# A change to a kernel

A Trainium2 kernel in Tile. Each change is traced through the code before it is run; then its result is given, and at the end why.

## The inputs

From the reference program:

~~~python
kernel_name = 'mk_conv_attn_hybrid_d4_conv_nchw128_1f9ecd'
~~~

The reference program's inputs, by name, type and shape:

~~~text
x: float32 [4, 128, 64, 64]
L0_conv_proj_w: float32 [128, 128]
L0_conv_in_proj_w: float32 [512, 128]
L0_conv_conv_w: float32 [256, 1, 4]
L0_conv_conv_b: float32 [256]
L0_conv_x_proj_w: float32 [40, 256]
L0_conv_dt_proj_w: float32 [256, 8]
L0_conv_dt_proj_b: float32 [256]
L0_conv_A_log: float32 [256, 16]
L0_conv_D: float32 [256]
L0_conv_out_proj_w: float32 [128, 256]
L1_conv_W_fc: float32 [128, 128]
L1_conv_b_fc: float32 [128]
L1_conv_gamma: float32 [128]
L1_conv_beta: float32 [128]
L2_attn_W: float32 [384, 128]
L2_attn_b: float32 [384]
L2_ffn_gate_w: float32 [64, 128]
L2_ffn_gate_b: float32 [64]
L2_ffn_weight1: float32 [64, 129, 512]
L2_ffn_weight2: float32 [64, 513, 128]
L3_attn_Wq: float32 [128, 128]
L3_attn_bq: float32 [128]
L3_attn_Wk: float32 [128, 128]
L3_attn_bk: float32 [128]
L3_attn_Wv: float32 [128, 128]
L3_attn_bv: float32 [128]
L3_ffn_gate_w: float32 [64, 128]
L3_ffn_gate_b: float32 [64]
L3_ffn_weight1: float32 [64, 129, 512]
L3_ffn_weight2: float32 [64, 513, 128]
~~~

## The kernel

This version passes the check below. Parts that the changes do not touch are left out, as marked.

~~~python
from contextlib import ExitStack
import concourse.bass as bass
import concourse.tile as tile
from concourse import mybir
from concourse._compat import with_exitstack
F32 = mybir.dt.float32
F16 = mybir.dt.float16
FP8 = mybir.dt.float8e4
AF = mybir.ActivationFunctionType
ALU = mybir.AluOpType
AX = mybir.AxisListType
PSUM = bass.MemoryType.PSUM
DRAM = bass.MemoryType.DRAM
P = 128
B = 4
C = 128
N = 4096
CH = 512
NCH = N // CH
NB = N // P
# ... lines 21 to 23 left out
def bc(ap, n):
    return ap.unsqueeze(1).to_broadcast([ap.shape[0], n, ap.shape[1]])
def bc_last(ap, n):
    return ap.unsqueeze(len(ap.shape)).to_broadcast([*ap.shape, n])
class Net:
    def __init__(self, tc, a):
        self.tc, self.nc, self.a = tc, tc.nc, a
    def setup(self, ctx):
        nc, tc, a = self.nc, self.tc, self.a
        k = ctx.enter_context(tc.tile_pool(name="const", bufs=1))
        cst = k.tile([P, 3 * P + 2], F32, tag="cst", name="cst")
        nc.sync.dma_start(cst, a["consts"])
        self.ident = cst[:, 0:P]
# ... lines 37 to 41 left out
        nc.vector.tensor_copy(self.sel.rearrange("p (i m) -> p i m", m=32), bc_last(self.ident[0:4, 0:4], 32))
        self.ones = k.tile([P, P], F32, tag="ones", name="ones")
        nc.vector.memset(self.ones, 1.0)
        self.eps = k.tile([P, 1], F32, tag="eps", name="eps")
        nc.vector.memset(self.eps, 1e-5)
        self.stats = k.tile([P, B, NCH, 6], F32, tag="stats", name="stats")
        self.bn = k.tile([P, 4], F32, tag="bn", name="bn")
        dram = ctx.enter_context(tc.tile_pool(name="dram", bufs=1, space=DRAM))
        self.x1 = [dram.tile([P, N], F32, tag=f"x1_{b}", name=f"x1_{b}") for b in range(B)]
        self.hg = [dram.tile([P, N], F32, tag=f"hg_{b}", name=f"hg_{b}") for b in range(B)]
    def transposed(self, psum, out, src):
        p, f = src.shape
        ps = psum.tile([P, CH], F32, tag="ps", name="ps_tr")
        self.nc.tensor.transpose(ps[:f, :p], src, self.ident[:p, :p])
        self.nc.vector.tensor_copy(out, ps[:f, :p])
    def layers01(self):
        nc, tc, a = self.nc, self.tc, self.a
        DS, DR, T = 16, 8, CH
        NT = N // T
# ... lines 61 to 68 stand in the diff
            bcp = ctx.enter_context(tc.tile_pool(name="l0bc", bufs=4))
# ... lines 70 to 80 stand in the diff
            dtT = wp.tile([DR, 2, P], F32, tag="dtT", name="dtT")
# ... lines 82 to 87 stand in the diff
            gb = wp.tile([P, 2], F32, tag="gb1", name="gb1")
            top = wp.tile([P, 1], F32, tag="top", name="top")
            with tc.tile_pool(name="l0t", bufs=2) as tp0:
                pw = tp0.tile([P, P], F32, tag="pw", name="pw", bufs=1)
                nc.sync.dma_start(pw, a["L0_conv_proj_w"])
                iw = tp0.tile([P, 4, P], F32, tag="iw", name="iw", bufs=1)
                nc.sync.dma_start(iw, a["L0_conv_in_proj_w"].rearrange("(k p) c -> p k c", p=P))
                xw = tp0.tile([40, 2 * P], F32, tag="xw", name="xw", bufs=1)
                nc.sync.dma_start(xw, a["L0_conv_x_proj_w"])
                dw = tp0.tile([P, 2, DR], F32, tag="dw", name="dw", bufs=1)
                nc.sync.dma_start(dw, a["L0_conv_dt_proj_w"].rearrange("(k p) r -> p k r", p=P))
                ow = tp0.tile([P, 2 * P], F32, tag="ow", name="ow", bufs=1)
                nc.sync.dma_start(ow, a["L0_conv_out_proj_w"])
                nc.scalar.dma_start(vec[:, :, 0:4], a["L0_conv_conv_w"].rearrange("(k p) j -> p k j", p=P))
                for i, n in enumerate(("conv_b", "dt_proj_b", "D")):
                    nc.scalar.dma_start(
                        vec[:, :, 4 + i : 5 + i], a[f"L0_conv_{n}"].rearrange("(k p) x -> p k x", p=P)
                    )
                nc.scalar.dma_start(A, a["L0_conv_A_log"].rearrange("(k p) n -> p k n", p=P))
# ... lines 107 to 112 stand in the diff
                        tT = tp0.tile([P, P], F32, tag="tT", name="tapwT")
                        self.transposed(ps, tT, t)
                        pp = ps.tile([P, CH], F32, tag="ps", name="ps_w")
                        nc.tensor.matmul(pp[:, :P], pw, tT, start=True, stop=True)
                        nc.vector.tensor_copy(wc[:, h, j, :], pp[:, :P])
                    tT = tp0.tile([P, P], F32, tag="tT", name="zwT")
                    self.transposed(ps, tT, iw[:, 2 + h, :])
                    pp = ps.tile([P, CH], F32, tag="ps", name="ps_w")
                    nc.tensor.matmul(pp[:, :P], pw, tT, start=True, stop=True)
                    nc.vector.tensor_copy(wz[:, h, :], pp[:, :P])
                    self.transposed(ps, xpT[:, h, :], xw[:, h * P : (h + 1) * P])
                    self.transposed(ps, dtT[:, h, :], dw[:, h, :])
# ... lines 125 to 133 left out
                nc.scalar.activation(t, wf, AF.Abs, accum_out=sw[:, 0:1])
                nc.scalar.activation(sw[:, 1:2], bcol, AF.Abs)
                nc.vector.scalar_tensor_tensor(top, sw[:, 0:1], 128.0, sw[:, 1:2], ALU.mult, ALU.add)
                nc.vector.tensor_scalar(top, top, 1.0 / TOP, 1e-30, ALU.mult, ALU.max)
                nc.vector.reciprocal(sw[:, 0:1], top)
                nc.vector.tensor_scalar(wf, wf, sw[:, 0:1], None, ALU.mult)
                self.transposed(ps, wT, wf)
                nc.vector.tensor_scalar(bcol, bcol, sw[:, 0:1], None, ALU.mult)
                t = tp0.tile([P, P], F32, tag="tT", name="diagb")
                nc.vector.tensor_scalar(t, self.ident, bcol, None, ALU.mult)
# ... lines 144 to 149 stand in the diff
                def load():
                    xt = s["xt"] = w2.tile([P, T + 3], F32, tag="xt", name="xt")
                    if c == 0:
                        nc.vector.memset(xt[:, 0:3], 0.0)
                        nc.sync.dma_start(xt[:, 3:], a["x"][b, :, 0:T])
                    else:
# ... lines 156 to 193 stand in the diff
                ap = bass.AP(
                    tensor=bcd.tensor, offset=bcd[n : n + 1, :].offset, ap=[[0, P], [DS * T, 2], [1, T]]
                )
                nc.sync.dma_start(bt, ap)
            def drive(s, n):
# ... lines 199 to 236 stand in the diff
                po = ps.tile([P, T], F32, tag="ps", name="ps_o")
                for h in range(2):
                    nc.tensor.matmul(po, opT[:, h, :], xc[:, h, :], start=h == 0, stop=h == 1)
                nc.vector.tensor_tensor(x1, po, s["xt"][:, 3:], ALU.add)
                nc.vector.bn_stats(self.stats[:, b, c, :], x1)
                nc.scalar.dma_start(self.x1[b][:, c * T : (c + 1) * T], x1)
            def layer0():
                todo = [before(b, c) for b in range(B) for c in range(NT)]
                for f in todo[0][1]:
# ... lines 246 to 251 stand in the diff
                for i in range(count):
                    k, n = divmod(i, DS)
                    if i + 2 < count:
                        rows(*at(i + 2))
# ... lines 256 to 278 stand in the diff
            nc.vector.memset(xs[:, :, 2 * P + 1 :], 0.0)
            es = wp.tile([P, NB, 2, P], F16, tag="es", name="es")
            ident8 = wp.tile([P, P], FP8, tag="ident8", name="ident8")
            nc.vector.tensor_copy(ident8, self.ident, saturate=False)
            rdeg = wp.tile([P, NB], F32, tag="rdeg", name="rdeg")
# ... lines 284 to 289 stand in the diff
                rstd = tp.tile([P, 1], F32, tag="rstd", name="rstd")
                nmr = tp.tile([P, 1], F32, tag="nmr", name="nmr")
                pg = ps.tile([P, CH], F32, tag="ps", name="ps_gm")
                nc.tensor.matmul(pg[:, :1], self.group, mv[:, 0:1], start=True, stop=True)
                nc.vector.tensor_copy(gm, pg[:, :1])
                nc.vector.tensor_tensor(nmr, mv[:, 0:1], gm, ALU.subtract)
                nc.vector.tensor_tensor(nmr, nmr, nmr, ALU.mult)
                nc.vector.tensor_tensor(nmr, nmr, mv[:, 1:2], ALU.add)
                pg = ps.tile([P, CH], F32, tag="ps", name="ps_gv")
                nc.tensor.matmul(pg[:, :1], self.group, nmr, start=True, stop=True)
                nc.scalar.activation(rstd, pg[:, :1], AF.Sqrt, bias=self.eps)
                nc.vector.reciprocal(rstd, rstd)
                nc.vector.scalar_tensor_tensor(nmr, gm, -1.0, rstd, ALU.mult, ALU.mult)
                xn = []
                for c in range(NCH):
                    x = wp.tile([P, CH], F32, tag=f"xn{c}", name="xn")
                    nc.sync.dma_start(x, self.x1[b][:, c * CH : (c + 1) * CH])
                    nc.scalar.activation(x, x, AF.Identity, scale=rstd, bias=nmr)
                    xn.append(x)
                def squares(c):
                    sq = tp.tile([P, CH], F32, tag="sq", name="sq")
                    nc.scalar.activation(sq, xn[c], AF.Square)
                    return sq
                def tokens(c):
                    sq = squares(c)
                    pc = ps.tile([P, CH], F32, tag="ps", name="ps_hc")
                    for v in range(4):
                        nc.tensor.matmul(
                            pc[:, v : v + 1], sq[:, v * P : (v + 1) * P], self.ones[:, 0:1], start=True, stop=True
                        )
                    nc.vector.tensor_scalar(hc[:, 4 * c : 4 * c + 4], pc[:, :4], 0.5, -HALF, ALU.mult, ALU.add)
                    pe = ps.tile([P, CH], F32, tag="ps", name="ps_e")
# ... lines 322 to 326 left out
                    nc.vector.tensor_tensor(xe, pe.rearrange("p (i c) -> p i c", c=P), bc(bfc, 4), ALU.add)
                    hi = xs[:, 4 * c : 4 * c + 4, 0:P]
                    nc.scalar.copy(hi, xe)
                    nc.gpsimd.tensor_tensor(xs[:, 4 * c : 4 * c + 4, P + 1 : 2 * P + 1], xe, hi, ALU.subtract)
                def row(c):
                    ph = ps.tile([P, CH], F32, tag="ps", name="ps_hb")
                    nc.tensor.matmul(ph, self.ones, squares(c), start=True, stop=True)
                    hb = tp.tile([P, CH], F32, tag="hb", name="hb")
                    nc.vector.tensor_scalar(hb, ph, 0.5, -HALF, ALU.mult, ALU.add)
                    return hb
                def compare(inc, hb, c, v):
                    pq = ps.tile([P, CH], F32, tag="ps", name="ps_g")
# ... lines 339 to 341 left out
                    nc.vector.scalar_tensor_tensor(
                        inc[:, v, :], pq, hc[:, v : v + 1], hb, ALU.subtract, ALU.is_gt, saturate=False
                    )
                def turn(inc, src, c, v):
                    pt = ps.tile([P, CH], F32, tag="ps", name="ps_t8")
                    for k in range(4):
                        nc.tensor.matmul(
                            pt[:, k * P : (k + 1) * P], src[:, k, v % 4 * P : (v % 4 + 1) * P], ident8,
                            start=True, stop=True,
# ... lines 351 to 357 stand in the diff
                            start=v == 0, stop=v == NB - 1,
                        )
                    nc.scalar.copy(ed[:, i, :], pe[:, : P + 1])
                    nc.vector.tensor_tensor(ed[:, i, :], pe[:, P + 1 : 2 * P + 2], ed[:, i, :], ALU.add)
                    if i == 3:
                        rd = rdeg[:, 4 * c : 4 * c + 4]
# ... lines 364 to 373 stand in the diff
                    if c >= 0:
                        inc = tp.tile([P, NB, CH], FP8, tag="inc", name="inc")
                        if c > 1:
                            d = ip.tile([P, NB, CH], FP8, tag=f"inc{c}", name=f"inc{c}")
                        panels[c] = d if c > 1 else inc
# ... lines 379 to 388 stand in the diff
                                src = tp.tile([P, 4, CH], FP8, tag="strip", name="strip")
                                nc.sync.dma_start(src, panels[q][:, 4 * c : 4 * c + 4, :])
# ... lines 391 to 413 stand in the diff
                    if c < NCH - 1:
                        ahead = diagonals(c + 1)
                    inc = panels[c]
                    if c > 1:
                        inc = tp.tile([P, NB, CH], FP8, tag="inc", name="inc_v")
                        for q in range(4):
                            nc.sync.dma_start(inc[:, 8 * q : 8 * q + 8, :], panels[c][:, 8 * q : 8 * q + 8, :])
                    pr = ps.tile([P, CH], F32, tag="ps", name="ps_r")
                    nc.tensor.matmul(pr, self.ones, dg.rearrange("p i v -> p (i v)"), start=True, stop=True)
# ... lines 423 to 429 stand in the diff
                                pv, es[:, e, k, :], inc[:, e, :],
                                start=e == 0 and k == 0, stop=e == NB - 1 and k == 1,
# ... lines 432 to 441 stand in the diff
            l0 = layer0()
            for _ in range(states + LAG):
                next(l0)
            for b in range(B):
                l1 = layer1(b)
                if b < B - 1:
                    done = 0
                    for k in range(states):
                        next(l0, None)
                        while done * states < work * (k + 1):
# ... lines 452 to 455 left out
            nc.vector.bn_aggr(bn[:, 2:4], stats.rearrange("p b c s -> p (b c s)"))
            nc.scalar.activation(bn[:, 0:1], bn[:, 3:4], AF.Sqrt, bias=self.eps)
            nc.vector.reciprocal(bn[:, 0:1], bn[:, 0:1])
            nc.vector.tensor_tensor(bn[:, 0:1], bn[:, 0:1], gb[:, 0:1], ALU.mult)
            nc.vector.tensor_tensor(bn[:, 1:2], bn[:, 2:3], bn[:, 0:1], ALU.mult)
            nc.vector.tensor_tensor(bn[:, 1:2], gb[:, 1:2], bn[:, 1:2], ALU.subtract)
    def layer1_end(self):
        nc = self.nc
        with self.tc.tile_pool(name="l1e", bufs=3) as tp, self.tc.tile_pool(
            name="l1eps", bufs=4, space=PSUM
        ) as ps:
            for b in range(B):
                for c in range(4):
                    sl = slice(c * 1024, (c + 1) * 1024)
                    o = tp.tile([P, 1024], F32, tag="o", name="o")
                    nc.scalar.dma_start(o, self.hg[b][:, sl])
                    x = tp.tile([P, 1024], F32, tag="x", name="x")
                    nc.sync.dma_start(x, self.x1[b][:, sl])
                    nc.scalar.activation(o, o, AF.Silu, scale=self.bn[:, 0:1], bias=self.bn[:, 1:2])
                    nc.gpsimd.tensor_tensor(x, x, o, ALU.add)
                    for h in range(2):
                        pt = ps.tile([P, 4, P], F32, tag="tr", name="ps_x")
                        for i in range(4):
                            k = 4 * h + i
                            nc.tensor.transpose(pt[:, i, :], x[:, k * P : (k + 1) * P], self.ident)
                        k = 8 * c + 4 * h
                        (nc.vector.tensor_copy if h else nc.scalar.copy)(self.X[:, b, k : k + 4, :], pt)
    def ln_stats(self, sp, b, j0, n):
        nc, X = self.nc, self.X
        st = sp.tile([P, n, 6], F32, tag="lnst", name="lnst")
        for j in range(n):
            nc.vector.bn_stats(st[:, j, :], X[:, b, j0 + j, :])
        nm = sp.tile([P, n], F32, tag="lnnm", name="lnnm")
        rs = sp.tile([P, n], F32, tag="lnrs", name="lnrs")
        d = sp.tile([P, n], F32, tag="lnd", name="lnd")
        nc.vector.tensor_tensor(nm, st[:, :, 1], st[:, :, 4], ALU.add)
        nc.vector.tensor_tensor(d, st[:, :, 1], st[:, :, 4], ALU.subtract)
        nc.vector.tensor_tensor(rs, st[:, :, 2], st[:, :, 5], ALU.add)
        nc.vector.scalar_tensor_tensor(d, d, C / 4.0, d, ALU.mult, ALU.mult)
        nc.vector.tensor_tensor(rs, rs, d, ALU.add)
        nc.vector.tensor_scalar(nm, nm, -0.5, None, ALU.mult)
        nc.scalar.activation(rs, rs, AF.Sqrt, bias=self.eps, scale=1.0 / C)
        nc.vector.reciprocal(rs, rs)
        return nm, rs
    def normed(self, z, b, j, nm, rs, i):
        self.nc.vector.tensor_scalar(
            z, self.X[:, b, j, :], nm[:, i : i + 1], rs[:, i : i + 1], ALU.add, ALU.mult
        )
    def attn2(self):
        nc, tc, a, X = self.nc, self.tc, self.a, self.X
        G = 4
        with ExitStack() as ctx:
            wp = ctx.enter_context(tc.tile_pool(name="a2w", bufs=1))
            sp = ctx.enter_context(tc.tile_pool(name="a2s", bufs=4))
            tp = ctx.enter_context(tc.tile_pool(name="a2t", bufs=3))
            ps = ctx.enter_context(tc.tile_pool(name="a2ps", bufs=3, space=PSUM))
            sps = ctx.enter_context(tc.tile_pool(name="a2n", bufs=1, space=PSUM))
            wT = wp.tile([P, 3, P], F32, tag="wT", name="wT2")
            w = wp.tile([P, 3, P], F32, tag="w", name="w2")
            nc.sync.dma_start(w, a["L2_attn_W"].rearrange("(k p) c -> p k c", p=P))
            pt = ps.tile([P, 3, P], F32, tag="tr", name="ps_w2")
            for k in range(3):
                nc.tensor.transpose(pt[:, k, :], w[:, k, :], self.ident)
            nc.vector.tensor_copy(wT, pt)
            bias = wp.tile([P, 3 * P], F32, tag="bias", name="bias2")
            nc.sync.dma_start(bias, a["L2_attn_b_row"].to_broadcast([P, 3 * P]))
            def project(b, g, nm, rs):
                zT = tp.tile([P, G, P], F32, tag="zT", name="zT2")
                pt = ps.tile([P, G, P], F32, tag="tr", name="ps_z2")
                for i in range(G):
                    j = G * g + i
                    z = sp.tile([P, P], F32, tag="z", name="z2")
                    self.normed(z, b, j, nm, rs, j % 16)
                    nc.tensor.transpose(pt[:, i, :], z, self.ident)
                nc.scalar.copy(zT, pt)
                qkv = tp.tile([P, G, 3 * P + 1], F32, tag=f"qkv{b % 2}", name="qkv")
                nc.gpsimd.memset(qkv[:, :, 3 * P :], 1.0)
                for i in range(G):
                    pq = ps.tile([P, 3 * P], F32, tag="qkv", name="ps_qkv")
                    nc.tensor.matmul(pq, zT[:, i, :], wT.rearrange("p k c -> p (k c)"), start=True, stop=True)
                    nc.vector.tensor_tensor(qkv[:, i, : 3 * P], pq, bias, ALU.add)
                qk = qkv[:, :, : 2 * P]
                ex = tp.tile([P, G, 2 * P], F32, tag="ex", name="ex")
                nc.scalar.activation(ex, qk, AF.Relu, scale=-1.0)
                nc.scalar.activation(ex, ex, AF.Exp, scale=-1.0)
                nc.vector.scalar_tensor_tensor(qk, qk, 0.0, ex, ALU.max, ALU.add)
                return qkv
            def turned(b, qkv):
                qkT = tp.tile([P, G, 2, P], F32, tag=f"qkT{b % 2}", name="qkT")
                for h in range(2):
                    pt = ps.tile([P, 2, 2, P], F32, tag="tr", name="ps_qkT")
                    for i in range(2):
                        for k in range(2):
                            nc.tensor.transpose(
                                pt[:, i, k, :], qkv[:, 2 * h + i, k * P : (k + 1) * P], self.ident
                            )
                    nc.scalar.copy(qkT[:, 2 * h : 2 * h + 2, :, :], pt)
                return qkT
            def attend(b, g, qkv, qkT, pS, S):
                pa = ps.tile([P, G, P], F32, tag="tr", name="ps_a")
                for i in range(G):
                    nc.tensor.matmul(pa[:, i, :], qkT[:, i, 1, :], qkT[:, i, 0, :], start=True, stop=True)
                AT = tp.tile([P, G, P], F32, tag="AT", name="AT")
                nc.vector.tensor_tensor(AT, pa, bc(self.causal, G), ALU.mult)
                for h in range(2):
                    po = ps.tile([P, 2, 2 * P], F32, tag="qkv", name="ps_o2")
                    for i in range(2):
                        j, k = G * g + 2 * h + i, 2 * h + i
# ... lines 564 to 567 left out
                        if j < NB - 1:
# ... lines 569 to 572 left out
                            S = sp.tile([P, P + 1], F32, tag=f"S{b % 2}", name="S")
                            nc.scalar.copy(S, pS)
                    rd = sp.tile([P, 2], F32, tag="rd", name="rd")
                    nc.vector.tensor_scalar(rd, po[:, :, P], 1e-6, None, ALU.add)
                    nc.vector.reciprocal(rd, rd)
                    for i in range(2):
                        x = X[:, b, G * g + 2 * h + i, :]
                        nc.vector.scalar_tensor_tensor(
                            x, po[:, i, :P], rd[:, i : i + 1], x, ALU.mult, ALU.add
                        )
                return S
            for p in range(B // 2):
                pS = [sps.tile([P, P + 1], F32, tag=f"S{r}", name=f"ps_S{r}") for r in range(2)]
                S, st, ready = [None, None], {}, None
                for u in [*((g, r) for g in range(NB // G) for r in range(2)), None]:
                    now = ready
                    if u:
                        g, r = u
                        if g % 4 == 0:
                            st[r] = self.ln_stats(sp, 2 * p + r, G * g, 16)
                        ready = g, r, project(2 * p + r, g, *st[r])
# ... lines 594 to 597 left out
    def attn3(self):
# ... lines 599 to 601 left out
        scale = float(C) ** -0.5
        with ExitStack() as ctx:
            wp = ctx.enter_context(tc.tile_pool(name="a3w", bufs=1))
            xp = ctx.enter_context(tc.tile_pool(name="a3x", bufs=1))
            sp = ctx.enter_context(tc.tile_pool(name="a3s", bufs=4))
            tp = ctx.enter_context(tc.tile_pool(name="a3t", bufs=3))
            ps = ctx.enter_context(tc.tile_pool(name="a3ps", bufs=2, space=PSUM))
            wT = wp.tile([P, 3, P], F32, tag="wT", name="wT3")
            pt = ps.tile([P, 3, P], F32, tag="tr", name="ps_w3")
            for k, n in enumerate("qkv"):
                w = tp.tile([P, P], F32, tag="w", name="w3")
                nc.sync.dma_start(w, a[f"L3_attn_W{n}"])
                nc.tensor.transpose(pt[:, k, :], w, self.ident)
            nc.vector.tensor_copy(wT, pt)
            bq = wp.tile([P, 1], F32, tag="bq", name="bq")
            nc.sync.dma_start(bq, a["L3_attn_bq"])
            bkv = wp.tile([P, 2, P], F32, tag="bkv", name="bkv3")
            for k, n in enumerate("kv"):
                nc.sync.dma_start(bkv[:, k, :], a[f"L3_attn_b{n}"].to_broadcast([P, P]))
            for b in range(B):
# ... lines 622 to 624 left out
                for c in range(NCH):
                    if c % 4 == 0:
                        nm, rs = self.ln_stats(sp, b, 4 * c, 16)
                    zT = tp.tile([P, 4, P], F32, tag="zT", name="zT3")
                    pt = ps.tile([P, 4, P], F32, tag="tr", name="ps_z3")
                    for i in range(4):
                        z = sp.tile([P, P], F32, tag="z", name="z3")
                        self.normed(z, b, 4 * c + i, nm, rs, (4 * c + i) % 16)
                        nc.tensor.transpose(pt[:, i, :], z, self.ident)
                    nc.scalar.copy(zT, pt)
                    pp = ps.tile([P, CH], F32, tag="ps", name="ps_q")
                    nc.tensor.matmul(pp, wT[:, 0, :], zT.rearrange("p i c -> p (i c)"), start=True, stop=True)
                    nc.scalar.activation(qT[:, c * CH : (c + 1) * CH], pp, AF.Identity, bias=bq)
                    for h in range(2):
                        j = 4 * c + 2 * h
                        pp = ps.tile([P, 2, 2 * P], F32, tag="ps", name="ps_kv3")
# ... lines 641 to 645 left out
                        nc.vector.tensor_tensor(
                            kv[:, j : j + 2, :, :].rearrange("p i k c -> p i (k c)"), pp,
                            bc(bkv.rearrange("p k c -> p (k c)"), 2), ALU.add,
                        )
                        for i, m in enumerate((self.notfirst, self.notlast)):
                            nc.vector.tensor_scalar(ke[:, j + i, :], kv[:, j + i, 0, :], m, None, ALU.mult)
                for g in range(NW // 4):
                    pm = ps.tile([P, 4, P], F32, tag="pm", name="ps_win")
                    for i in range(4):
                        n = 4 * g + i
                        terms = [(kv[:, 2 * n, 0, :], 2 * n), (kv[:, 2 * n + 1, 0, :], 2 * n + 1)]
                        if n > 0:
                            terms += [(ke[:, 2 * n - 2, :], 2 * n - 2), (kv[:, 2 * n - 1, 0, :], 2 * n - 1)]
                        if n < NW - 1:
                            terms += [(kv[:, 2 * n + 2, 0, :], 2 * n + 2), (ke[:, 2 * n + 3, :], 2 * n + 3)]
                        for t, (kk, j) in enumerate(terms):
                            nc.tensor.matmul(
                                pm[:, i, :], kk, kv[:, j, 1, :], start=t == 0, stop=t == len(terms) - 1
                            )
                    M = tp.tile([P, 4, P], F32, tag="M", name="M")
                    nc.scalar.activation(M, pm, AF.Copy, scale=scale)
                    for h in range(2):
# ... lines 668 to 674 left out
                        nc.vector.tensor_tensor(X[:, b, j : j + 4, :], X[:, b, j : j + 4, :], po, ALU.add)
    def ffn(self, name, out=None):
        nc, tc, a, X = self.nc, self.tc, self.a, self.X
        EG = 4
        NG = E // EG
        M = 32
        with ExitStack() as ctx:
            wp = ctx.enter_context(tc.tile_pool(name="fw", bufs=1))
            big = ctx.enter_context(tc.tile_pool(name="fb", bufs=2))
            tp = ctx.enter_context(tc.tile_pool(name="ft", bufs=4))
            sp = ctx.enter_context(tc.tile_pool(name="fs", bufs=4))
            ew = ctx.enter_context(tc.tile_pool(name="fe", bufs=2))
            ps = ctx.enter_context(tc.tile_pool(name="fps", bufs=2, space=PSUM))
            aps = ctx.enter_context(tc.tile_pool(name="fa", bufs=2, space=PSUM))
            gw = wp.tile([E, P], F32, tag="gw", name="gw")
            nc.scalar.dma_start(gw, a[f"{name}_gate_w"])
            gwT = wp.tile([P, E], F32, tag="gwT", name="gwT")
            self.transposed(ps, gwT, gw)
            gb = wp.tile([P, 1], F32, tag="gb", name="gb")
            b2 = wp.tile([P, P], F32, tag="b2", name="b2")
# ... lines 695 to 697 left out
            pooled = wp.tile([P, E * B + M], F32, tag="pooled", name="pooled")
            nc.vector.memset(pooled[:, E * B :], 0.0)
            weights = []
            def load(g):
# ... lines 702 to 704 left out
                w2 = ew.tile([P, EG, 4, P], F32, tag="w2", name="w2f")
                nc.sync.dma_start(w2, a[f"{name}_weight2"][e0 : e0 + EG, 0:HF, :].rearrange("e (p c) o -> p e c o", c=4))
                b1 = ew.tile([EG, HF], F32, tag="b1", name="b1")
                nc.scalar.dma_start(b1, a[f"{name}_weight1"][e0 : e0 + EG, C, :])
                return w1, w2, b1
            route, dens = [], []
            for p in range(B // 2):
                lg = big.tile([P, N], F32, tag="lg", name="lg")
                zs = [[big.tile([P, 4, P], F32, tag="z", name="zf", bufs=17) for r in range(2)] for c in range(NCH)]
                for c in range(NCH):
                    pl = ps.tile([P, CH], F32, tag="ps", name="ps_l")
                    for r in range(2):
                        if c % 4 == 0:
                            if r == 0:
                                st = {}
                            st[r] = self.ln_stats(sp, 2 * p + r, 4 * c, 16)
                        pt = ps.tile([P, 4, P], F32, tag="tr", name="ps_t")
                        for i in range(4):
                            j = 4 * c + i
                            self.normed(zs[c][r][:, i, :], 2 * p + r, j, *st[r], j % 16)
                            nc.tensor.transpose(pt[:, i, :], zs[c][r][:, i, :], self.ident)
                        zT = tp.tile([P, 4, P], F32, tag="s", name="zTf")
                        (nc.vector.tensor_copy if r else nc.scalar.copy)(zT, pt)
# ... lines 728 to 730 left out
                    nc.scalar.activation(lg[:, c * CH : (c + 1) * CH], pl, AF.Identity, bias=gb)
                m8 = sp.tile([P, TOPK], F32, tag="m8", name="m8")
                nc.vector.max(m8, lg)
                ch = wp.tile([P, N], F32, tag="ch", name="ch")
                nc.vector.match_replace(ch, m8, lg, -3.0e38)
                nmax = sp.tile([P, 1], F32, tag="nmax", name="nmax")
                nc.vector.tensor_scalar(nmax, m8[:, 0:1], -1.0, None, ALU.mult)
                den = sp.tile([P, 1], F32, tag="den", name="den")
                nc.scalar.activation(lg, lg, AF.Exp, bias=nmax, accum_out=den)
                nc.scalar.activation(ch, ch, AF.Exp, bias=nmax)
                nc.vector.reciprocal(den, den)
                nc.vector.tensor_tensor(lg, lg, ch, ALU.subtract)
                route.append(lg)
                dens.append(den)
                pp = aps.tile([P, P], F32, tag="acc", name="ps_p")
                for c in range(NCH):
                    pt = ps.tile([P, 4, P], F32, tag="tr", name="ps_rt")
                    for i in range(4):
                        nc.tensor.transpose(pt[:, i, :], lg[:, (4 * c + i) * P : (4 * c + i + 1) * P], self.ident)
                    rt = tp.tile([P, 4, P], F32, tag="s", name="rt")
                    nc.scalar.copy(rt, pt)
                    for i in range(4):
                        j = 4 * c + i
                        for r in range(2):
                            nc.tensor.matmul(
                                pp[r * E : (r + 1) * E, :], rt[:, i, r * E : (r + 1) * E], zs[c][r][:, i, :],
                                start=j == 0, stop=j == NB - 1,
                            )
                pd = tp.tile([P, P], F32, tag="s2", name="pd", bufs=3)
                nc.vector.tensor_scalar(pd, pp, den, None, ALU.mult)
                pt = ps.tile([P, P], F32, tag="tr", name="ps_pt")
                nc.tensor.transpose(pt, pd, self.ident)
# ... lines 763 to 767 left out
            outT = wp.tile([P, B, E], F32, tag="outT", name="outT")
            for q in range(NG // 4):
                po = aps.tile([P, 4, P], F32, tag="acc", name="ps_eo")
                for k in range(4):
                    g = 4 * q + k
                    w1, w2, b1 = load(g)
                    ph = ps.tile([P, HF], F32, tag="ps", name="ps_h")
# ... lines 775 to 783 left out
                    for c in range(4):
                        nc.tensor.transpose(pt[:, c, :], h[:, c, :], self.ident)
                    hT = tp.tile([P, 4, P], F32, tag="s2", name="hT", bufs=3)
                    nc.vector.tensor_copy(hT, pt)
                    for c in range(4):
                        for i in range(EG):
                            nc.tensor.matmul(
                                po[i * M : (i + 1) * M, k, :], hT[:, c, i * M : (i + 1) * M], w2[:, i, c, :],
# ... lines 792 to 794 left out
                nc.scalar.copy(eo, po)
                pt = ps.tile([P, 4, P], F32, tag="tr", name="ps_oT")
                for k in range(4):
                    nc.tensor.transpose(pt[:, k, :], eo[:, k, :], self.ident)
# ... lines 799 to 816 left out
                            po = ps.tile([P, 4, P], F32, tag="ps", name="ps_f")
# ... lines 818 to 823 left out
                            po = ps.tile([P, CH], F32, tag="ps", name="ps_f")
# ... lines 825 to 858 left out
def kernel(**inputs):
# ... lines 860 to 879 left out
    arrays, aps = {}, {}
    for n, v in given.items():
        arrays[f"in_{n}"] = np.ascontiguousarray(v)
        aps[n] = nc.dram_tensor(f"in_{n}", v.shape, mybir.dt.from_np(v.dtype), kind="ExternalInput").ap()
# ... lines 884 to 888 left out
~~~

## The check

Each version is built for the chip and then run in the instruction-level simulator with its race detector on. The run must end, and the outputs must be finite and agree with the reference within bounds. A version can fail by a data race, a semaphore race, a deadlock, NaN or inf, wrong values, a read of memory that it has not written, or a refusal by the build. The simulator fills memory that was never written with NaN and refuses most reads of bytes that still belong to an earlier tile. Tile gives a tile its slot at its first write; tiles of one tag take their slots in the order in which the code first writes them, while other ready work may be reordered; a deadlock over slots is found when the kernel is built. The race detector takes semaphore waits and drains, with what follows from them, as order. Queue order serves between TensorE's matmuls and transposes, except in the row-tile case below; on another engine it does not order a compute instruction's write after an earlier compute instruction's read, whatever the distance. It also counts as data races, when nothing orders them, two engines on one PSUM bank and 32-partition quadrant, reads included; two matmuls from different row tiles of one tiling mode into one bank and quadrant; and two Pool instructions in which different Q7 cores both read or both write the same 16 partitions, the cores being counted from each operand's start partition. A wait on an engine's compute instruction covers its earlier compute instructions. Most reads of SBUF or PSUM bytes last written under another tensor's name are refused, padding included.

## Change 1, to the kernel above

~~~diff
--- before.py
+++ after.py
@@ -61,8 +61,9 @@
         HALF = 16.0 * 16.0 / 4.0
         TOP = 2.0**14
         W_ROW, W_TOK, W_CMP, W_TURN, W_EDGE, W_DEG, W_VERT = 1200, 1000, 850, 1000, 7700, 2048, 4096
-        SLOTS = (5, 7, 9, 11, 13)
-        LAG = 6 * 2
+        G = 8
+        TO_POOL = (1, 4, 6, 9, 12, 14)
+        LAG = 5 * 2
         with ExitStack() as ctx:
             wp = ctx.enter_context(tc.tile_pool(name="aw", bufs=1))
             w2 = ctx.enter_context(tc.tile_pool(name="l0p", bufs=2))
@@ -70,11 +71,8 @@
             tp = ctx.enter_context(tc.tile_pool(name="l1t", bufs=2))
             dp = ctx.enter_context(tc.tile_pool(name="l0d", bufs=3, space=DRAM))
             ip = ctx.enter_context(tc.tile_pool(name="l1i", bufs=1, space=DRAM))
-            ps = ctx.enter_context(tc.tile_pool(name="aps", bufs=2, space=PSUM))
-            eps = ctx.enter_context(tc.tile_pool(name="l1e", bufs=1, space=PSUM))
+            ps = ctx.enter_context(tc.tile_pool(name="aps", bufs=4, space=PSUM))
             aps = ctx.enter_context(tc.tile_pool(name="l0a", bufs=2, space=PSUM))
-            hps = ctx.enter_context(tc.tile_pool(name="l0h", bufs=1, space=PSUM))
-            yps = ctx.enter_context(tc.tile_pool(name="l0y", bufs=1, space=PSUM))
             wc = wp.tile([P, 2, 4, P], F32, tag="wc", name="wc")
             wz = wp.tile([P, 2, P], F32, tag="wz", name="wz")
             xpT = wp.tile([P, 2, 40], F32, tag="xpT", name="xpT")
@@ -82,6 +80,7 @@
             opT = wp.tile([P, 2, P], F32, tag="opT", name="opT")
             vec = wp.tile([P, 2, 7], F32, tag="vec", name="vec")
             A = wp.tile([P, 2, DS], F32, tag="A", name="A")
+            dD = wp.tile([P, 2, P], F32, tag="dD", name="dD")
             carry = wp.tile([P, DS, 2], F32, tag="carry", name="carry")
             wT = wp.tile([P, P], F32, tag="wT", name="wT")
             bfc = wp.tile([P, P], F32, tag="bfc", name="bfc")
@@ -107,6 +106,7 @@
                 nc.scalar.activation(A, A, AF.Exp)
                 nc.vector.tensor_scalar(A, A, -1.0, None, ALU.mult)
                 for h in range(2):
+                    nc.vector.tensor_scalar(dD[:, h, :], self.ident, vec[:, h, 6:7], None, ALU.mult)
                     for j in range(4):
                         t = tp0.tile([P, P], F32, tag="t", name="tapw")
                         nc.vector.tensor_scalar(t, iw[:, h, :], vec[:, h, j : j + 1], None, ALU.mult)
@@ -144,6 +144,16 @@
                 pp = ps.tile([P, CH], F32, tag="ps", name="ps_w")
                 nc.tensor.matmul(pp[:, :P], self.ones, t, start=True, stop=True)
                 nc.vector.tensor_copy(bfc, pp[:, :P])
+            late = ctx.enter_context(tc.tile_pool(name="late", bufs=1))
+            order = []
+            def act(i):
+                if order:
+                    tc.add_manual_dep(
+                        i.ins, order[-1].name,
+                        mybir.DependencyInfo(mybir.DependencyClass.NoSync, mybir.DependencyReason.DATA),
+                        reason="order",
+                    )
+                order[:] = [i.ins]
             def before(b, c):
                 s = dict(b=b, c=c)
                 t0 = c * T
@@ -156,38 +166,49 @@
                         nc.sync.dma_start(xt, a["x"][b, :, t0 - 3 : t0 + T])
                 def project():
                     xt = s["xt"]
+                    s["ps"] = [ps.tile([P, T], F32, tag="ps", name="ps_c") for h in range(2)]
+                    for h in range(2):
+                        for j in range(4):
+                            nc.tensor.matmul(
+                                s["ps"][h], wc[:, h, j, :], xt[:, j : j + T], start=j == 0, stop=j == 3
+                            )
+                def conv():
                     xc = s["xc"] = w2.tile([P, 2, T], F32, tag="xc", name="xc")
                     for h in range(2):
-                        pc = ps.tile([P, T], F32, tag="ps", name="ps_c")
-                        for j in range(4):
-                            nc.tensor.matmul(pc, wc[:, h, j, :], xt[:, j : j + T], start=j == 0, stop=j == 3)
-                        nc.scalar.activation(xc[:, h, :], pc, AF.Silu, bias=vec[:, h, 4:5])
+                        act(nc.scalar.activation(xc[:, h, :], s["ps"][h], AF.Silu, bias=vec[:, h, 4:5]))
                 def small():
                     xc = s["xc"]
-                    xd = s["xd"] = w2.tile([40, T], F32, tag="xd", name="xd")
-                    px = ps.tile([P, T], F32, tag="ps", name="ps_xd")
+                    px = s["px"] = ps.tile([P, T], F32, tag="ps", name="ps_xd")
                     for h in range(2):
                         nc.tensor.matmul(px[:40, :], xpT[:, h, :], xc[:, h, :], start=h == 0, stop=h == 1)
-                    nc.scalar.copy(xd, px[:40, :])
+                def rows_out():
+                    xd = s["xd"] = w2.tile([40, T], F32, tag="xd", name="xd")
+                    act(nc.scalar.copy(xd, s["px"][:40, :]))
                     bcd = s["bcd"] = dp.tile([2 * DS, T], F32, tag="bcd", name="bcd")
                     nc.scalar.dma_start(bcd, xd[DR:40, :])
                 def delta():
-                    xd = s["xd"]
-                    dl = s["dl"] = w2.tile([P, 2, T], F32, tag="dl", name="dl")
-                    sp = s["sp"] = w2.tile([P, 2, T], F32, tag="sp", name="sp", bufs=1)
+                    s["ps"] = [ps.tile([P, T], F32, tag="ps", name="ps_d") for h in range(2)]
                     for h in range(2):
-                        pd = ps.tile([P, T], F32, tag="ps", name="ps_d")
-                        nc.tensor.matmul(pd, dtT[:, h, :], xd[0:DR, :], start=True, stop=True)
-                        nc.scalar.activation(sp[:, h, :], pd, AF.Abs, bias=vec[:, h, 5:6])
-                        nc.scalar.activation(dl[:, h, :], pd, AF.Relu, bias=vec[:, h, 5:6])
-                    nc.scalar.activation(sp, sp, AF.Exp, scale=-1.0)
-                    nc.scalar.activation(sp, sp, AF.Ln, bias=1.0)
+                        nc.tensor.matmul(s["ps"][h], dtT[:, h, :], s["xd"][0:DR, :], start=True, stop=True)
+                def parts(h):
+                    if h == 0:
+                        s["dl"] = w2.tile([P, 2, T], F32, tag="dl", name="dl")
+                        s["sp"] = late.tile([P, 2, T], F32, tag="sp", name="sp")
+                    act(nc.scalar.activation(s["sp"][:, h, :], s["ps"][h], AF.Abs, bias=vec[:, h, 5:6]))
+                    act(nc.scalar.activation(s["dl"][:, h, :], s["ps"][h], AF.Relu, bias=vec[:, h, 5:6]))
+                def exp():
+                    act(nc.scalar.activation(s["sp"], s["sp"], AF.Exp, scale=-1.0))
+                def ln():
+                    act(nc.scalar.activation(s["sp"], s["sp"], AF.Ln, bias=1.0))
                 def inputs():
                     dl = s["dl"]
                     nc.gpsimd.tensor_tensor(dl, dl, s["sp"], ALU.add)
                     dx = s["dx"] = w2.tile([P, 2, T], F32, tag="dx", name="dx")
                     nc.gpsimd.tensor_tensor(dx, dl, s["xc"], ALU.mult)
-                return s, [load, project, small, delta, inputs]
+                return s, [
+                    load, project, conv, small, rows_out, delta, lambda: parts(0), lambda: parts(1), exp, ln,
+                    inputs,
+                ]
             def rows(s, n):
                 bcd = s["bcd"]
                 bt = s["bt", n] = bcp.tile([P, 2, T], F32, tag="bt", name="bt")
@@ -199,38 +220,65 @@
                 db = s["db", n] = w2.tile([P, 2, T], F32, tag="db", name="db")
                 nc.gpsimd.tensor_tensor(db, s["dx"], bc(s["bt", n][:, 0, :], 2), ALU.mult)
             def state(s, n, h):
-                c, db = s["c"], s["db", n]
+                b, c, db = s["b"], s["c"], s["db", n]
                 if h == 0:
-                    s["ho", n] = w2.tile([P, 2, T], F32, tag="ho", name="ho", bufs=5)
-                ho = s["ho", n]
-                dA = aps.tile([P, T], F32, tag="dA", name="dA")
-                nc.scalar.activation(dA, s["dl"][:, h, :], AF.Exp, scale=A[:, h, n : n + 1])
+                    s["hs"] = aps.tile([P, 2, T], F32, tag="hs", name="hs")
+                    s["ho", n] = w2.tile([P, 2, T], F32, tag="ho", name="ho", bufs=6)
+                hs, ho = s["hs"], s["ho", n]
+                ct = bc(s["bt", n][:, 1, :], 2)
+                split = b == 0 and n in TO_POOL
+                act(nc.scalar.activation(hs[:, h, :], s["dl"][:, h, :], AF.Exp, scale=A[:, h, n : n + 1]))
                 init = 0.0 if c == 0 else carry[:, n, h : h + 1]
-                hs = hps.tile([P, T], F32, tag="hs", name="hs")
-                nc.vector.tensor_tensor_scan(hs, dA, db[:, h, :], init, ALU.mult, ALU.add)
+                to = ho if split else hs
+                nc.vector.tensor_tensor_scan(to[:, h, :], hs[:, h, :], db[:, h, :], init, ALU.mult, ALU.add)
+                if h == 0:
+                    return
+                if split:
+                    if c < NT - 1:
+                        act(nc.scalar.copy(carry[:, n, :], ho[:, :, T - 1]))
+                    nc.gpsimd.tensor_tensor(ho, ho, ct, ALU.mult)
+                    return
                 if c < NT - 1:
-                    nc.vector.tensor_copy(carry[:, n, h : h + 1], hs[:, T - 1 :])
-                nc.vector.tensor_tensor(ho[:, h, :], hs, s["bt", n][:, 1, :], ALU.mult)
-                if n % 2 and h:
-                    nc.gpsimd.tensor_tensor(ho, ho, s["ho", n - 1], ALU.add)
+                    nc.vector.tensor_copy(carry[:, n, :], hs[:, :, T - 1])
+                nc.vector.tensor_tensor(ho, hs, ct, ALU.mult)
+                if b == 0 or n % G == 0:
+                    return
+                if n % G == 1:
+                    s["sum", n // G] = w2.tile([P, 2, T], F32, tag="ho", name="ho_s", bufs=6)
+                    nc.gpsimd.tensor_tensor(s["sum", n // G], ho, s["ho", n - 1], ALU.add)
+                else:
+                    nc.gpsimd.tensor_tensor(s["sum", n // G], s["sum", n // G], ho, ALU.add)
+            def skip(s):
+                s["y"] = [ps.tile([P, T], F32, tag="ps", name=f"ps_y{h}") for h in range(2)]
+                for h in range(2):
+                    nc.tensor.matmul(s["y"][h], dD[:, h, :], s["xc"][:, h, :], start=True, stop=False)
             def total(s, n):
-                if n == 1:
-                    s["y"] = [yps.tile([P, T], F32, tag=f"y{h}", name=f"y{h}") for h in range(2)]
+                if s["b"] == 0:
+                    if n == 0:
+                        skip(s)
+                    terms = [s["ho", n]]
+                elif n == DS - 1:
+                    skip(s)
+                    terms = [s["sum", k] for k in range(DS // G)]
+                else:
+                    return
                 for h in range(2):
-                    nc.tensor.matmul(s["y"][h], self.ident, s["ho", n][:, h, :], start=n == 1, stop=n == DS - 1)
+                    for k, t in enumerate(terms):
+                        nc.tensor.matmul(
+                            s["y"][h], self.ident, t[:, h, :],
+                            start=False, stop=n == DS - 1 and k == len(terms) - 1,
+                        )
+            def project_z(s):
+                s["pz"] = [ps.tile([P, T], F32, tag="ps", name="ps_z") for h in range(2)]
+                for h in range(2):
+                    nc.tensor.matmul(s["pz"][h], wz[:, h, :], s["xt"][:, 3:], start=True, stop=True)
             def gates(s):
-                zs = s["zs"] = w2.tile([P, 2, T], F32, tag="zs", name="zs", bufs=1)
+                zs = s["zs"] = late.tile([P, 2, T], F32, tag="zs", name="zs")
                 for h in range(2):
-                    pz = ps.tile([P, T], F32, tag="ps", name="ps_z")
-                    nc.tensor.matmul(pz, wz[:, h, :], s["xt"][:, 3:], start=True, stop=True)
-                    nc.scalar.activation(zs[:, h, :], pz, AF.Silu)
+                    act(nc.scalar.activation(zs[:, h, :], s["pz"][h], AF.Silu))
             def gate(s):
-                xc = s["xc"]
                 for h in range(2):
-                    nc.vector.scalar_tensor_tensor(
-                        xc[:, h, :], xc[:, h, :], vec[:, h, 6:7], s["y"][h], ALU.mult, ALU.add
-                    )
-                nc.gpsimd.tensor_tensor(xc, xc, s["zs"], ALU.mult)
+                    nc.vector.tensor_tensor(s["xc"][:, h, :], s["y"][h], s["zs"][:, h, :], ALU.mult)
             def after(s):
                 b, c, xc = s["b"], s["c"], s["xc"]
                 x1 = w2.tile([P, T], F32, tag="x1", name="x1", bufs=1)
@@ -246,6 +294,20 @@
                     f()
                 count = len(todo) * DS
                 at = lambda i: (todo[i // DS][0], i % DS)
+                slots = dict(zip((9, 12, 13, 15, 16, 18, 19, 20, 21, 22, 24), range(11)))
+                def steps(k, u):
+                    if k > 0:
+                        if u == 4:
+                            gate(todo[k - 1][0])
+                        if u == 7:
+                            after(todo[k - 1][0])
+                    if k < len(todo):
+                        if u == 9:
+                            project_z(todo[k][0])
+                        if u == 10:
+                            gates(todo[k][0])
+                    if k + 1 < len(todo) and u in slots:
+                        todo[k + 1][1][slots[u]]()
                 rows(*at(0))
                 rows(*at(1))
                 drive(*at(0))
@@ -256,23 +318,17 @@
                     if i + 1 < count:
                         drive(*at(i + 1))
                     state(*at(i), 0)
+                    steps(k, 2 * n)
                     yield
                     state(*at(i), 1)
-                    if n == 6:
-                        gates(todo[k][0])
-                    if n % 2 == 0 and i > 2:
-                        total(*at(i - 3))
-                    if k > 0 and n == 3:
-                        gate(todo[k - 1][0])
-                    if k > 0 and n == 5:
-                        after(todo[k - 1][0])
-                    if k + 1 < len(todo) and n in SLOTS:
-                        todo[k + 1][1][SLOTS.index(n)]()
+                    if i > 1:
+                        total(*at(i - 2))
+                    steps(k, 2 * n + 1)
                     yield
-                total(*at(count - 3))
+                total(*at(count - 2))
                 total(*at(count - 1))
-                gate(todo[-1][0])
-                after(todo[-1][0])
+                for u in (4, 7):
+                    steps(len(todo), u)
                 yield
             xs = wp.tile([P, NB, 2 * P + 2], F16, tag="xs", name="xs")
             nc.vector.memset(xs[:, :, P : P + 1], 1.0)
@@ -284,6 +340,15 @@
             hc = wp.tile([P, NB], F32, tag="hcl", name="hcl")
             stats = wp.tile([P, B, NCH, 6], F32, tag="stats1", name="stats1")
             def layer1(b):
+                waiting = []
+                def later(k, f):
+                    waiting.append([k, f])
+                def due():
+                    for w in list(waiting):
+                        w[0] -= 1
+                        if w[0] == 0:
+                            waiting.remove(w)
+                            w[1]()
                 mv = tp.tile([P, 2], F32, tag="mv", name="mv")
                 nc.vector.bn_aggr(mv, self.stats[:, b, :, :].rearrange("p c s -> p (c s)"))
                 gm = tp.tile([P, 1], F32, tag="gm", name="gm")
@@ -351,7 +416,7 @@
                         )
                     nc.scalar.copy(inc[:, v, :], pt, saturate=False)
                 def edges(inc, ed, c, i):
-                    pe = eps.tile([P, CH], F32, tag="e", name="ps_ed")
+                    pe = ps.tile([P, CH], F32, tag="ps", name="ps_ed")
                     for v in range(NB):
                         nc.tensor.matmul(
                             pe[:, : 2 * P + 2], inc[:, v, i * P : (i + 1) * P], xs[:, v, :],
@@ -364,10 +429,11 @@
                         nc.vector.tensor_scalar(rd, ed[:, :, P], 1.0, None, ALU.max)
                         nc.vector.reciprocal(rd, rd)
                         e = ed[:, :, :P]
+                        hi = es[:, 4 * c : 4 * c + 4, 0, :]
+                        lo = es[:, 4 * c : 4 * c + 4, 1, :]
                         nc.gpsimd.tensor_tensor(e, e, bc_last(rd, P), ALU.mult)
-                        hi = es[:, 4 * c : 4 * c + 4, 0, :]
-                        nc.scalar.copy(hi, e)
-                        nc.gpsimd.tensor_tensor(es[:, 4 * c : 4 * c + 4, 1, :], e, hi, ALU.subtract)
+                        later(2, lambda: nc.scalar.copy(hi, e))
+                        later(4, lambda: nc.gpsimd.tensor_tensor(lo, e, hi, ALU.subtract))
                 panels = [None] * NCH
                 last = None
                 for c in range(NCH - 1, -2, -1):
@@ -379,10 +445,12 @@
                         hb = row(c)
                         ed = tp.tile([P, 4, P + 1], F32, tag="ed", name="ed")
                         yield W_ROW
+                        due()
                     for q in range(8):
                         if c == NCH - 1:
                             tokens(q)
                             yield W_TOK
+                            due()
                         if 0 <= c < q:
                             src = last[0][:, 4 * c : 4 * c + 4, :]
                             if q > c + 1:
@@ -391,23 +459,28 @@
                             for v in range(4 * q, 4 * q + 4):
                                 turn(inc, src, c, v)
                                 yield W_TURN
+                                due()
                         elif c >= 0:
                             for v in range(4 * q, 4 * q + 4):
                                 compare(inc, hb, c, v)
                                 yield W_CMP
+                                due()
                         if c > 1:
                             nc.sync.dma_start(d[:, 4 * q : 4 * q + 4, :], inc[:, 4 * q : 4 * q + 4, :])
                         if last and q % 2:
                             edges(*last, c + 1, q // 2)
                             yield W_EDGE
+                            due()
                     last = (inc, ed)
                 def diagonals(c):
                     dg = tp.tile([P, 4, P], F32, tag="hb", name="dg")
                     for i in range(4):
-                        nc.gpsimd.tensor_scalar(
-                            dg[:, i, :], self.ident, rdeg[:, 4 * c + i : 4 * c + i + 1], None, ALU.mult
+                        nc.scalar.activation(
+                            dg[:, i, :], self.ident, AF.Copy, scale=rdeg[:, 4 * c + i : 4 * c + i + 1]
                         )
                     return dg
+                while waiting:
+                    due()
                 ahead = diagonals(0)
                 for c in range(NCH):
                     dg = ahead
@@ -423,7 +496,8 @@
                     rb = tp.tile([P, CH], F32, tag="rb", name="rb")
                     nc.scalar.copy(rb, pr)
                     yield W_DEG
-                    pv = eps.tile([P, CH], F32, tag="e", name="ps_v")
+                    due()
+                    pv = ps.tile([P, CH], F32, tag="ps", name="ps_v")
                     for e in range(NB):
                         for k in range(2):
                             nc.tensor.matmul(
@@ -432,10 +506,15 @@
                             )
                         if e % 4 == 3:
                             yield W_VERT
+                            due()
                     nc.vector.scalar_tensor_tensor(rb, pv, top, rb, ALU.mult, ALU.mult)
                     nc.gpsimd.tensor_tensor(rb, rb, xn[c], ALU.add)
-                    nc.vector.bn_stats(stats[:, b, c, :], rb)
-                    nc.sync.dma_start(self.hg[b][:, c * CH : (c + 1) * CH], rb)
+                    def finish(c=c, rb=rb):
+                        nc.vector.bn_stats(stats[:, b, c, :], rb)
+                        nc.sync.dma_start(self.hg[b][:, c * CH : (c + 1) * CH], rb)
+                    later(3, finish)
+                for w in waiting:
+                    w[1]()
             work = NCH * (W_ROW + W_TOK + 4 * W_EDGE + W_DEG + 8 * W_VERT)
             work += NCH * (NCH + 1) // 2 * 4 * W_CMP + NCH * (NCH - 1) // 2 * 4 * W_TURN
             states = NT * DS * 2
~~~

### Trace

1. The diff, hunk by hunk.
- Constants: `SLOTS` goes; `G = 8`, `TO_POOL`, `LAG` 12 to 10.
- Pools: `aps` (variable `ps`, tag "ps") grows from 2 to 4 bufs; `l1e`, `l0h`, `l0y` go; `l0a` stays at 2.
- `dD` [P,2,P] is new, written as `ident` times `vec[:, h, 6:7]`.
- SBUF pool `late` and `act()`, a NoSync chain over ScalarE instructions.
- `before` splits into 11 stages; PSUM tiles `ps_c`, `ps_xd`, `ps_d` now live across stages; `sp` moves to `late`.
- `state`: `hs` [P,2,T] in `l0a`, scan in place or into `ho`; tag "ho" has 6 bufs and also holds `ho_s`.
- `skip`/`total`: `ps_y0`, `ps_y1` come from tag "ps"; `project_z`, `gates`, `gate` are separated.
- `steps` and `slots` place the stages; `total(i - 2)` runs every trip.
- `layer1`: `later`/`due` defer four instructions; `ps_ed`, `ps_v` move to tag "ps"; `diagonals` moves to ScalarE.

2. PSUM space. Tag "ps": [P,512] fp32 is 2 KiB, one bank, 4 bufs, 4 banks. Tag "hs": [P,2,512] fp32 is 4 KiB, 2 banks, 2 bufs, 4 banks. Total 8; the Trainium skill, "PSUM — Partial Sum Buffer", gives 8 banks per partition. It fits exactly.

3. SBUF space. New: `dD` 1 KiB, one more `ho` buf 4 KiB; `sp` and `zs` (4 KiB each) move to `late`, opened after `l0t` closes. Growth is small; no total can be formed from the printed lines.

4. The `add_manual_dep` argument order: `i.ins` is the new instruction, `order[-1].name` the previous one. The builder's reading of direction is not in the printed lines; nothing below rests on it.

5. Lifetime of `ps_y` for b = 0. Trip i = 16k+n calls `total(*at(i - 2))` after `state(.., 1)`. For chunk k = 0, `total(s, 0)` runs at i = 2, after `steps(0, 4)` and before `steps(0, 5)`. `skip(s)` writes both tiles with `start=True`: two of the four "ps" slots. `total(s, 15)` runs at i = 17, with `stop`. `gate` reads them at `steps(1, 4)`, i = 18. So for b = 0 the pair is held through a whole chunk. Does `gate(k-1)` come before `skip(k)`? At n = 2: `steps(k, 4)` precedes `total(*at(i - 2))`, so the old pair's readers are written first. Two slots remain for everything else.

6. Do two slots suffice for chunk k in b = 0? Prologue: `todo[0][1]` runs all stages in turn with no y pair; at most `ps_c` ×2, then `ps_xd`, then `ps_d` ×2, each read in the next stage or two. Steady state:
- u = 7: `after` takes `po` (3 held), read at once by `tensor_tensor(x1, po, ...)`.
- u = 9: `project_z` takes `ps_z` ×2 (4 held); `load` uses no PSUM.
- u = 10: `gates` reads both.
- u = 12: `project` takes `ps_c` ×2; u = 13: `conv` reads them.
- u = 15: `small` takes `ps_xd`; u = 16: `rows_out` reads it.
- u = 18: `delta` takes `ps_d` ×2; u = 19, 20: `parts` read them.
Every allocation finds its slot released by a reader earlier in the code. Layer 0 alone never exceeds 4.

7. Interleave with layer 1. The warm-up runs `states + LAG` = 256 + 10 = 266 yields, two per trip: through the second yield of i = 132, that is k = 8, n = 4, `steps(8, 9)` included. `gate(todo[7])` at u = 4 and `after(todo[7])` at u = 7 are written, so `self.x1[0]` and `self.stats[:, 0]` are complete before `layer1(0)` reads them. At the pause `ps_z` ×2 of chunk 8 are held, unread; `layer1(0)` has two slots; lines 452 to 455 are left out. The loop calls `next(l0, None)` first, which writes `gates`.

8. For b ≥ 1, `skip` runs at `n == DS - 1`, i.e. trip n = 1 of the next chunk after the first yield; `gate` follows at `steps(k, 4)`, one yield later. Layer 0 holds across a yield: `ps_y` ×2 (u = 3), `ps_z` ×2 (9), `ps_c` ×2 (12), `ps_xd` (15), `ps_d` (18, 19): never above 2. Layer 1 holds across yields only `pv`, one slot; `pe` in `edges`, `pq`, `pt`, `ph`, `pr` are consumed before the yield. With `pv` open, layer 0 needs 2 more: 3. In `tokens`, `pc` is read before `pe` is taken. Peak 4 or below; no cycle over "ps".

9. Tag "ho", 6 bufs. b = 0: `ho` n is read by `total` two trips later; 3 live. b ≥ 1: n = 0 `ho0`; n = 1 `ho1`, `sum0` reads both; n = 2..7 add and release; n = 8 `ho8`; n = 9 `ho9`, `sum1`: live `sum0`, `ho8`, `ho9`, `sum1` = 4. Next chunk, n = 1: `sum0`, `sum1` old, `ho0`, `ho1`, `sum0` new = 5, then `total` releases the old sums. Across the b = 0 to 1 border: `ho14`, `ho15`, `ho0`, `ho1`, `sum0`, with `ho14` read at n = 0: at most 5. Within 6.

10. Single-buffer `late` tiles. `zs`(k) is written at u = 10, read at u = 4 of k+1, rewritten at u = 10 of k+1. `sp`(k+1) is written at u = 19, read at u = 24. `xc`(k+1) at u = 13 needs `xc`(k-1) free: last read by `after` at u = 7. `xt`(k+1) at u = 9 likewise. `dl`(k+1), `dx`(k+1) replace those of k-1, finished. `rows` for k+1 first runs at n = 14, after `rows_out` at n = 8; `drive` at n = 15, after `inputs` at n = 12.

11. Operands in `state`. The scan has one PSUM tensor input `hs[:, h, :]`, `db` in SBUF, `carry` a pointer scalar; output fp32. In place, each element is read before it is written. `tensor_tensor(ho, hs, ct, ...)` reads two banks through one PSUM operand; "Advanced Engine Details and Errata" allows several banks in one instruction on trn2. In the split path GpSimd touches only `ho` and `ct`, both SBUF. ScalarE writes bank h = 1 while VectorE works on bank h = 0: different banks. `carry[:, n, :]` is [P,2], written after both scans, for c < NT-1, read only when c > 0. The ScalarE read of `ho[:, :, T - 1]` precedes the Pool overwrite through the tile's tracked write-after-read.

12. Values. y = `dD`ᵀ·xc + Σ ho; `dD` is diagonal, so this is D·xc, as the removed `scalar_tensor_tensor` gave. b ≥ 1: `sum0` covers n = 0..7, `sum1` n = 8..15. Tail: the loop totals up to count-3; `count - 2` returns, `count - 1` does the work; `steps(len(todo), 4/7)` gates and stores. `gate` overwrites `xc` after `skip` read it.

13. Deferred work. `hi`, `e`, `lo` are locals of each `edges` call, so the closures are right. `edges` i = 3 is at q = 7; the copy fires at the second `due()`, the subtraction at the fourth, within the next c. `ed` has 2 bufs: the new c's `ed` is first written by `edges` one iteration later, after its slot's deferred readers; the other is live. c = -1 leftovers drain in `while waiting`. `finish` for `rb`(c) fires three yields on, before `rb`(c+2); the last via `for w in waiting`. `activation(Copy, scale=rdeg[...])` uses a [P,1] fp32 pointer scale, which "ScalarE: Activation LUTs" lists as allowed; whether the builder accepts it for Copy is not shown.

14. Weighing. No fault is found. The riskiest new access is tag "ps" with `ps_y` held for a chunk at b = 0; it is closed by `gate` at `u == 4` preceding `total(*at(i - 2))`, and by each later pair being read before the next is taken. Residual risks: the edge direction in `act`, SBUF space, the Copy scale. The forecast is a pass.

Verdict before the run: it passes the check (chance of passing: 62 in 100).

### Result

The version passed the check. It also gave the right result on a Trainium2 chip.

## Why change 1 passed

A near version read memory that it had not written, or went out of bounds:

~~~text
RuntimeError: Attempt to read data for sbuf tensor es_269 (id: 54) accessed memory that's uninitialized
~~~

From that version to this one:

~~~diff
--- before.py
+++ after.py
@@ -480,4 +480,6 @@
                         )
                     return dg
+                while waiting:
+                    due()
                 ahead = diagonals(0)
                 for c in range(NCH):
~~~

The change defers the two writes of `es` in `edges`: `later(2, lambda: nc.scalar.copy(hi, e))` and `later(4, lambda: nc.gpsimd.tensor_tensor(lo, e, hi, ALU.subtract))`. The rule comes from the code: a queued write is traced only when enough `due()` calls follow, or by the closing `for w in waiting`, and a read traced earlier has no writer to wait on.

The last `edges(*last, c + 1, q // 2)` runs at c = -1, q = 7, i = 3, and queues `es[:, 0:4, 0, :]` and `es[:, 0:4, 1, :]`. One `due()` follows, leaving counts 1 and 3. `while waiting: due()` runs three times and traces both writes before the `pv` matmuls.

Without it, the `due()` after `yield W_DEG` fires the copy and leaves the subtraction at 2. The matmuls for e = 0..3 then read `es[:, e, k, :]` with no `due()` between them, so e = 0, k = 1 reads an unwritten half for b = 0. The message names `es_269` as uninitialized but no slice; in the printed lines `es[:, 0:4, 1, :]` is the only part of `es` still unwritten when the `pv` matmuls start. Before the change both writes stood directly inside `edges`. On a chip the near version would likely add stale values into `pv` for c = 0 (not run).

The trace in hindsight. The forecast was right. Step 13 closed the real risk: "c = -1 leftovers drain in `while waiting`", though step 14 ranked tag "ps" as riskiest instead. Step 13 is loose in one place: "the copy fires at the second `due()`, the subtraction at the fourth, within the next c" holds for c ≥ 0; at c = -1 no next c exists, and they fire on the first and third drain calls. Step 7 rested on left-out lines; steps 3, 4 and the Copy scale in 13 were open. The build and the correct chip result settle SBUF space, the `add_manual_dep` call and the pointer scale for this kernel.

To carry over. When a change defers writes through a countdown queue, count the ticks between the last enqueue and the first reader of those bytes. Check that a drain stands before that reader wherever the ticks fall short.
